# A change to a kernel

A Trainium2 kernel in raw Bass. Each change is traced through the code before it is run; then its result is given, and at the end why.

## The inputs

From the reference program:

~~~python
kernel_name = 'mk_xattn_seq_d1_seqx_r4_c5e457'
~~~

The reference program's inputs, by name, type and shape:

~~~text
x: float32 [4, 512, 512]
ctx_2048: float32 [4, 64, 512]
mask_Bx1xSxS2_ff0: float32 [4, 1, 512, 64]
L0_xattn_Wq: float32 [512, 512]
L0_xattn_bq: float32 [512]
L0_xattn_Wk: float32 [512, 128]
L0_xattn_bk: float32 [128]
L0_xattn_Wv: float32 [512, 128]
L0_xattn_bv: float32 [128]
L0_xattn_Wo: float32 [512, 512]
L0_xattn_bo: float32 [512]
L0_xattn_gamma: float32 [512]
L0_xattn_beta: float32 [512]
~~~

## The kernel

This version passes the check below. Parts that the changes do not touch are left out, as marked.

~~~python
from contextlib import ExitStack
import numpy as np
import concourse.bass as bass
from concourse import mybir
ALU = mybir.AluOpType
ACT = mybir.ActivationFunctionType
AX = mybir.AxisListType
F32 = mybir.dt.float32
F32R = mybir.dt.float32r
BF16 = mybir.dt.bfloat16
P = 128
B, L, S, D = 4, 512, 64, 512
NH, KVH = 32, 8
HD = D // NH
NC = D // P
HPC = NH // NC
KPC = KVH // NC
PAIRS = HPC // 2
GRP = NH // KVH
BLK = 32
NB = L // BLK
EPS = 1e-6
SCALE = 0.25
C_MASK, C_SPREAD = 0, P
C_ROUNDED = C_SPREAD + NC * P
C_ID, C_MAX = C_ROUNDED, C_ROUNDED + P
C_SUM = C_MAX + PAIRS * P
C_HEAD = C_SUM + (NC + 2) * BLK
C_HALF = C_HEAD + GRP
C_ALL = C_HALF + 2
ITEMS = {
    "lead": ["Q0", "Q1", "Q2"],
    "first": ["Q3", "Q0", "Q1", "Q2", "R0", "R1", "R2", "R3"],
    "loop": ["Q3", "O0", "O1", "Q0", "Q1", "O2", "Q2", "O3", "R0", "R1", "R2", "R3"],
    "last": ["Q3", "O0", "O1", "O2", "O3", "R0", "R1", "R2", "R3"],
}
BEFORE = len(ITEMS["lead"]) + len(ITEMS["first"])
PER_LOOP = len(ITEMS["loop"])
def item(b, name, part):
    at = ITEMS[part].index(name)
    if part == "lead":
        return at
    if part == "first":
        return len(ITEMS["lead"]) + at
    return PER_LOOP * b - PER_LOOP + BEFORE + at
def bank_of(name, part):
    return item(1, name, part) % 2
def cross_attention(nc, x_t, x_n, ctx_t, mask_t, wq, bq, wk, bk, wv, bv, wo, bo, gamma, beta, consts, out):
    with ExitStack() as ctx:
        def sb(name, shape, dt=F32):
            return ctx.enter_context(nc.sbuf_tensor(name, shape, dt))
        def sem(name):
            return ctx.enter_context(nc.semaphore(name))
        const = sb("const", [P, C_ALL])
        const_r = sb("const_r", [P, C_ROUNDED], F32R)
        ctx_sb = sb("ctx_sb", [P, NC, B * S])
        wk_sb = sb("wk_sb", [P, NC, P])
        wv_sb = sb("wv_sb", [P, NC, P])
        bq_sb = sb("bq_sb", [P, NC])
        bk_sb = sb("bk_sb", [P, 1])
        bv_sb = sb("bv_sb", [P, P])
        bo_sb = sb("bo_sb", [P, D])
        gamma_sb = sb("gamma_sb", [P, D])
        beta_sb = sb("beta_sb", [P, D])
        wq_hi = sb("wq_hi", [P, NC, D], F32R)
        wq_lo = sb("wq_lo", [P, NC, D], F32R)
        wo_hi = sb("wo_hi", [P, NC, D], F32R)
        wo_lo = sb("wo_lo", [P, NC, D], F32R)
        xt_raw = sb("xt_raw", [P, NC, L])
# ... lines 70 to 77 left out
        v_blk = sb("v_blk", [P, KVH, 2, HD])
# ... lines 79 to 82 left out
        blk_max = sb("blk_max", [P, PAIRS, NB])
        oth_max = sb("oth_max", [P, PAIRS, NB])
        tok_max = sb("tok_max", [P, PAIRS, NB])
        max_rest = sb("max_rest", [P, PAIRS, NB])
        max_cols = sb("max_cols", [P, NB, BLK], BF16)
        max_rows = sb("max_rows", [P, L], BF16)
        neg_pick = sb("neg_pick", [P, PAIRS * P], BF16)
        probs = sb("probs", [P, 2, PAIRS, L])
# ... lines 91 to 96 left out
        res_x = sb("res_x", [P, NC, D])
        y = sb("y", [P, NC, D])
        stats = sb("stats", [P, NC, 6])
        mean_var = sb("mean_var", [P, NC, 2])
        var_eps = sb("var_eps", [P, NC])
        rstd = sb("rstd", [P, NC])
        eps = sb("eps", [P, 1])
        neg_half = sb("neg_half", [P, 1])
        ps_s = ctx.enter_context(nc.psum_tensor("ps_s", [P, PAIRS, L], F32))
        ps_o = ctx.enter_context(nc.psum_tensor("ps_o", [P, L], F32))
        ps_z = ctx.enter_context(nc.psum_tensor("ps_z", [P, L], F32))
# ... lines 108 to 114 stand in the diff
        res_in = [sem(f"res_in{t}") for t in range(NC)]
        x_in = [sem(f"x_in{k}") for k in range(NC)]
        mask_in = sem("mask_in")
# ... lines 118 to 123 stand in the diff
        rep_done = sem("rep_done")
        rep_copied_a = sem("rep_copied_a")
        rep_copied_d = sem("rep_copied_d")
        v_done = sem("v_done")
        v_copied = sem("v_copied")
        wq_hi_ready = sem("wq_hi_ready")
        wq_lo_ready = sem("wq_lo_ready")
        wo_hi_ready = sem("wo_hi_ready")
        wo_lo_ready = sem("wo_lo_ready")
        x_hi_ready = sem("x_hi_ready")
        x_lo_ready = sem("x_lo_ready")
# ... lines 135 to 146 left out
        exp_done = sem("exp_done")
        pv_done = sem("pv_done")
        o_copied = sem("o_copied")
        z_read = sem("z_read")
        rsum_hi_done = sem("rsum_hi_done")
        rsum_ready = sem("rsum_ready")
        item_done = sem("item_done")
        last_out_done = sem("last_out_done")
        q_read = sem("q_read")
        q_hi_done = sem("q_hi_done")
        norm_done = sem("norm_done")
# ... lines 158 to 160 left out
        res_ready = sem("res_ready")
        resid_done = sem("resid_done")
        stats_done = sem("stats_done")
# ... lines 164 to 167 left out
        scaled = sem("scaled")
        y_ready = sem("y_ready")
        end_y_ready = sem("end_y_ready")
        pick = o_hi[:, 0:KVH * P // L, :].rearrange("p c n -> p (c n)")
        block = ctx.enter_context(nc.Block())
        def row(a):
            return a.rearrange("(o n) -> o n", o=1)
        @block.sync
# ... lines 176 to 185 stand in the diff
            for t in range(NC):
                sp.dma_start(res_x[:, t, :], wo[t * P:(t + 1) * P, :]).then_inc(res_in[t], 16)
            def store(bt, t):
                sp.wait_ge(y_ready, 4 * bt + t + 1)
                sp.dma_start(out[bass.ds((bt * NC + t) * P, P), :], y[:, t, :]).then_inc(y_dma[t], 16)
            def load_next(b):
                sp.wait_ge(x_lo_ready, 4 * b + 4)
                for k in range(NC):
                    sp.dma_start(xt_raw[:, k, :], x_t[b + 1, k] if isinstance(b, int) else
                                 x_t[bass.ds(b + 1, 1), k].rearrange("o p n -> (o p) n")).then_inc(x_in[k], 16)
                sp.wait_ge(mask_ready, b + 1)
                for h in range(2):
# ... lines 198 to 209 stand in the diff
                    for t in range(NC):
                        store(b - 1, t)
            load_next(0)
            tails(0, "first")
            with sp.Fori(1, B - 1) as b:
# ... lines 215 to 234 stand in the diff
                        pe.wait_ge(x_lo_ready, 4 * b + k + 1)
                    wh = wq_hi[:, k, c * P:(c + 1) * P]
                    wl = wq_lo[:, k, c * P:(c + 1) * P]
                    mm(dst, wh, x_hi[:, k, :], start=k == 0, stop=False)
                    mm(dst, wh, x_lo[:, k, :], start=False, stop=False)
                    last = mm(dst, wl, x_hi[:, k, :], start=False, stop=k == NC - 1)
                last.then_inc(item_done, 1)
            def spread_item(bt, c, bank, free=None, second=0):
                pe.wait_ge(rsum_ready, bt + 1 + second)
                if free:
                    pe.wait_ge(*free)
# ... lines 246 to 255 stand in the diff
                if free:
                    pe.wait_ge(*free)
                pe.wait_ge(o_lo_ready, 4 * bt + 4)
                for c in range(NC):
                    last = out_products(ps_w[:, bank, :], c, t)
                last.then_inc(item_done, 1)
            def scores(b, c):
# ... lines 263 to 267 left out
                for j in range(PAIRS):
                    if j % 2 == 0 and not (isinstance(i, int) and i == 0):
                        pe.wait_ge(exp_done, 2 * i - 1 + j // 2)
                    kv, g = KPC * c + j // 2, 2 * (j % 2)
                    q = q_parts[:, c % 2, j // 2, :]
                    mm(ps_s[:, j, :], k_blk[:, 0, kv, g:g + 2, :], q, start=True, stop=False, skip_group_check=True)
                    mm(ps_s[:, j, :], k_blk[:, 1, kv, g:g + 2, :], q, start=False, stop=False, skip_group_check=True)
                    last = mm(ps_s[:, j, :], const_r[:, C_MASK:C_MASK + P], mask_parts[:],
                              start=False, stop=True, skip_group_check=True)
# ... lines 277 to 310 stand in the diff
            last.then_inc(kt_done, 1)
            def v_item(half):
                if half == 0:
                    pe.wait_ge(v_in, 2 * 16)
                else:
                    pe.wait_ge(v_copied, 1)
                for b in (2 * half, 2 * half + 1):
                    for k in range(NC):
                        for h in range(2):
                            last = mm(ps_z[h * S:(h + 1) * S, b * P:(b + 1) * P], ctx_sb[:, k, b * S:(b + 1) * S],
                                      wv_sb[:, k, :], start=k == 0, stop=k == NC - 1)
                last.then_inc(v_done, 1)
            def replicate(half):
                for part, parts in enumerate((kt_hi, kt_lo)):
                    if half == 0:
                        pe.wait_ge(kt_split, part + 1)
                    elif part:
                        pe.wait_ge(rep_copied_d, 1)
                    else:
                        pe.wait_ge(rep_copied_a, 1)
                    for i in range(KVH // 2):
                        kv = half * KVH // 2 + i
                        last = mm(ps_s[:, 2 * part + i // 2, (i % 2) * B * S:(i % 2 + 1) * B * S],
                                  pick[:, kv * P:(kv + 1) * P], parts[:], start=True, stop=True)
# ... lines 335 to 342 stand in the diff
            def pair_of_steps(b, part):
                tail = part == "loop"
                scores(b + 1, 0)
                q_item(b + 1, 1, bank_of("Q1", part), (resid_done, 4 * b - 2) if tail else None)
                if tail:
# ... lines 348 to 370 stand in the diff
            def iteration(b, part):
                tail = part != "first"
                scores(b, 2)
# ... lines 374 to 381 stand in the diff
                if part != "last":
# ... lines 383 to 390 stand in the diff
                    pair_of_steps(b, part)
            pair_of_steps(-1, "lead")
            iteration(0, "first")
            pe.wait_ge(wo_lo_ready, NC)
            with pe.Fori(1, B - 1) as b:
# ... lines 396 to 426 stand in the diff
                go(x_hi[:, k, :], xt_raw[:, k, :], ACT.Copy).then_inc(x_hi_ready, 1)
            def mask_round(b):
                act.wait_ge(mask_in, 32 * (b + 1))
                go(mask_parts[0:S, :], mask_raw[0:S, :], ACT.Copy)
                go(mask_rnd[S:P, :], mask_raw[S:P, :], ACT.Copy).then_inc(mask_rounded, 1)
            def q_high(b, c, n, bank):
                act.wait_ge(item_done, n + 1)
                for h in range(2):
                    r = slice(h * 64, h * 64 + 64)
                    go(q_parts[r, c % 2, h, :], ps_w[r, bank, :], ACT.Identity,
                       bias=bq_sb[r, c:c + 1]).then_inc(q_hi_done, 1)
            def exps(b, c):
                for g in range(2):
                    act.wait_ge(shifted, 2 * (4 * b + c) + g + 1)
                    go(probs[:, c % 2, 2 * g:2 * g + 2, :], ps_s[:, 2 * g:2 * g + 2, :], ACT.Exp).then_inc(exp_done, 1)
            def copy_out(b, c, again):
# ... lines 443 to 445 left out
                go(o_sb[:, c, :], ps_o[:], ACT.Copy).then_inc(o_copied, 1)
            def rsum_high(b):
                act.wait_ge(z_read, b + 1)
                go(rsum_hi[:, 0, :], rsum[:, 0, :], ACT.Copy).then_inc(rsum_hi_done, 1)
            def o_high(bt, c):
                act.wait_ge(norm_done, 4 * bt + c + 1)
                go(o_hi[:, c, :], o_sb[:, c, :], ACT.Copy).then_inc(o_hi_ready, 1)
            def scale(bt, t):
                act.wait_ge(gamma_done, 4 * bt + t + 1)
                act.wait_ge(rstd_done, 4 * bt + t + 1)
                go(y[:, t, :], y[:, t, :], ACT.Copy, scale=rstd[:, t:t + 1]).then_inc(scaled, 1)
            act.wait_ge(zeroed, 4)
            go(var_eps[:, 0:1], eps[:], ACT.Exp)
            act.wait_ge(const_in, 16)
            go(pick.rearrange("p (h o d) -> p h o d", h=KVH, d=HD),
               const[:, C_ID:C_ID + P].rearrange("p (h o d) -> p h o d", h=KVH, o=1).broadcast_to([P, KVH, P // HD, HD]),
               ACT.Copy).then_inc(pick_ready, 1)
            for k in range(NC):
                x_high(0, k)
            def copy_hi(half):
                act.wait_ge(rep_done, half + 1)
                kv = slice(half * KVH // 2, (half + 1) * KVH // 2)
# ... lines 468 to 479 stand in the diff
                exps(b + 1, 0)
                if part != "lead":
                    copy_out(b, 3, again=tail)
                if tail:
                    scale(b - 1, 1)
                if part != "lead":
                    rsum_high(b)
                q_high(b + 1, 2, item(b, "Q2", part), bank_of("Q2", part))
                exps(b + 1, 1)
                if part != "lead":
                    o_high(b, 0)
                    o_high(b, 1)
                copy_out(b + 1, 0, again=part != "lead")
                if tail:
                    scale(b - 1, 2)
                if part != "lead":
                    o_high(b, 2)
                    o_high(b, 3)
                if tail:
                    scale(b - 1, 3)
            def iteration(b, part):
                tail = part != "first"
                q_high(b, 3, item(b, "Q3", part), bank_of("Q3", part))
                exps(b, 2)
                copy_out(b, 1, again=tail)
                if part != "last":
# ... lines 506 to 509 left out
                    q_high(b + 1, 0, item(b, "Q0", part), bank_of("Q0", part))
                exps(b, 3)
                copy_out(b, 2, again=tail)
                if tail:
                    scale(b - 1, 0)
                if part == "first":
                    for k in range(NC):
                        act.wait_ge(res_in[k], 16)
                        go(wo_hi[:, k, :], res_x[:, k, :], ACT.Copy).then_inc(wo_hi_ready, 1)
                if part != "last":
                    pair_of_steps(b, part)
            pair_of_steps(-1, "lead")
            iteration(0, "first")
            with act.Fori(1, B - 1) as b:
                iteration(b, "loop")
# ... lines 525 to 535 left out
        def _(dve):
            v = nc.vector
            def q_low(b, c, bank):
                for h in range(2):
                    r, o = slice(h * 64, h * 64 + 64), slice(64 - h * 64, 128 - h * 64)
                    dve.wait_ge(q_hi_done, 2 * (4 * b + c) + h + 1)
                    last = v.scalar_tensor_tensor(q_parts[o, c % 2, h, :], ps_w[r, bank, :], bq_sb[r, c:c + 1],
                                                  q_parts[r, c % 2, h, :].bitcast(F32), ALU.add, ALU.subtract)
                last.then_inc(q_read, 1)
            def maxima(b, c, tile=None):
                i = 4 * b + c
                cols = max_cols[:, :, 0:3 * PAIRS].rearrange("p n (j e) -> p j n e", e=3)
                for g in range(2):
                    dve.wait_ge(scores_done, 2 * i + g + 1)
                    if tile and g == 0:
                        dve.wait_ge(stats_done, 4 * tile[0] + tile[1] + 1)
                    v.tensor_reduce(blk_max[:, 2 * g:2 * g + 2, :], ps_s[:, 2 * g:2 * g + 2, :].rearrange(
                        "p j (n r) -> p j n r", r=BLK), AX.X, ALU.max, apply_transpose=True).then_inc(max_done, 1)
                    if tile and g == 0:
                        mean_of(tile[1])
# ... lines 556 to 573 left out
            def reciprocals(b, tile=None, chunks=NC, second=0):
                dve.wait_ge(pv_done, 4 * b + chunks)
                if tile:
                    dve.wait_ge(stats_done, 4 * tile[0] + tile[1] + 1)
                v.reciprocal(rsum[:, second, :], ps_z[:]).then_inc(z_read, 1)
                if tile:
                    mean_of(tile[1])
            def split_reciprocals(b, second):
                dve.wait_ge(z_read, b + 1 + second)
                v.tensor_copy(rsum_hi[:, second, :], rsum[:, second, :]).then_inc(rsum_hi_done, 1)
                dve.wait_ge(rsum_hi_done, b + 1 + second)
                v.tensor_tensor(rsum_lo[:, second, :], rsum[:, second, :], rsum_hi[:, second, :].bitcast(F32),
# ... lines 586 to 589 left out
            def normalise(b, c, part, tile=None):
                dve.wait_ge(item_done, item(b, f"R{c}", part) + 1)
                dve.wait_ge(o_copied, 4 * b + c + 1)
                if tile:
                    dve.wait_ge(stats_done, 4 * tile[0] + tile[1] + 1)
                v.tensor_tensor(o_sb[:, c, :], ps_w[:, bank_of(f"R{c}", part), :], o_sb[:, c, :],
                                ALU.mult).then_inc(norm_done, 1)
# ... lines 597 to 613 stand in the diff
                dve.wait_ge(resid_done, 4 * bt + t + 1)
# ... lines 615 to 623 stand in the diff
                v.tensor_copy(wq_hi[:, k, :], y[:, k, :]).then_inc(wq_hi_ready, 1)
                dve.wait_ge(wq_hi_ready, k + 1)
                v.tensor_tensor(wq_lo[:, k, :], y[:, k, :], wq_hi[:, k, :].bitcast(F32), ALU.subtract).then_inc(wq_lo_ready, 1)
            def copy_lo(half):
                dve.wait_ge(rep_done, half + 1)
                kv = slice(half * KVH // 2, (half + 1) * KVH // 2)
                v.tensor_copy(k_rep[:, :, 1, kv, :].rearrange("p b h s -> p h b s"),
                              ps_s[:, 2:4, :].rearrange("p k (e b s) -> p (k e) b s", e=2, b=B)).then_inc(rep_copied_d, 1)
            def v_copy(half):
                dve.wait_ge(v_done, half + 1)
                b = slice(2 * half, 2 * half + 2)
                v.tensor_tensor(v_rows[:, b, :], ps_z[:].rearrange("p (b n) -> p b n", b=B)[:, b, :],
# ... lines 636 to 642 stand in the diff
            v.tensor_copy(kt_hi[:], kt[:]).then_inc(kt_split, 1)
            dve.wait_ge(kt_split, 1)
            v.tensor_tensor(kt_lo[:], kt[:], kt_hi[:].bitcast(F32), ALU.subtract).then_inc(kt_split, 1)
            wq_split(2)
            copy_lo(0)
            wq_split(3)
            copy_lo(1)
            dve.wait_ge(zeroed, 2)
            mask_low(0)
            q_low(0, 0, bank_of("Q0", "lead"))
            def pair_of_steps(b, part):
                tail = part == "loop"
                maxima(b + 1, 0, (b - 1, 1) if tail else None)
                q_low(b + 1, 1, bank_of("Q1", part))
                if part == "lead":
                    dve.wait_ge(v_in, 2 * 16)
                    v_copy(0)
                if tail:
                    times_gamma(b - 1, 1)
                    residual(b - 1, 2, part)
                    statistics(b - 1, 2)
                if part != "lead":
                    reciprocals(b, (b - 1, 2) if tail else None)
                maxima(b + 1, 1)
                q_low(b + 1, 2, bank_of("Q2", part))
                if part == "lead":
                    v_copy(1)
                if tail:
                    residual(b - 1, 3, part)
                    times_gamma(b - 1, 2)
                    statistics(b - 1, 3)
                if part != "lead":
                    normalise(b, 0, part, (b - 1, 3) if tail else None)
                    normalise(b, 1, part)
                    if tail:
                        times_gamma(b - 1, 3)
                    normalise(b, 2, part)
                    normalise(b, 3, part)
            def iteration(b, part):
                tail = part != "first"
                maxima(b, 2)
                q_low(b, 3, bank_of("Q3", part))
                if tail:
                    residual(b - 1, 0, part)
                    statistics(b - 1, 0)
                maxima(b, 3, (b - 1, 0) if tail else None)
                if part != "last":
                    mask_low(b + 1)
                if tail:
                    residual(b - 1, 1, part)
                    times_gamma(b - 1, 0)
                if part != "last":
                    q_low(b + 1, 0, bank_of("Q0", part))
                if tail:
                    statistics(b - 1, 1)
                if part != "last":
                    pair_of_steps(b, part)
            pair_of_steps(-1, "lead")
            iteration(0, "first")
            with dve.Fori(1, B - 1) as b:
                iteration(b, "loop")
            iteration(B - 1, "last")
            b = B - 1
            reciprocals(b, (b - 1, 1), chunks=3)
            split_reciprocals(b, 0)
# ... lines 708 to 716 stand in the diff
            split_reciprocals(b, 1)
            times_gamma(b - 1, 1)
            normalise(b, 3, "last")
            times_gamma(b - 1, 2)
# ... lines 721 to 735 stand in the diff
            def k_blocks(b, c):
                kv = slice(KPC * c, KPC * (c + 1))
                head = const[:, C_HEAD:C_HEAD + GRP].rearrange("p (o g r) -> p o g r", o=1, r=1).broadcast_to([P, KPC, GRP, S])
                for part in range(2):
                    src = k_rep[:, b, part, kv, :] if isinstance(b, int) else \
                        k_rep[:, bass.ds(b, 1), part, kv, :].rearrange("p o h s -> p (o h) s")
                    last = gp.tensor_tensor(k_blk[:, part, kv, :, :],
                                            src.rearrange("p h (o s) -> p h o s", o=1).broadcast_to([P, KPC, GRP, S]),
                                            head, ALU.mult)
                last.then_inc(k_ready, 1)
            def v_blocks(b):
                src = v_rows[:, b, :] if isinstance(b, int) else v_rows[:, bass.ds(b, 1), :].rearrange("p o n -> p (o n)")
                half = const[:, C_HALF:C_HALF + 2].rearrange("p (o h r) -> p o h r", o=1, r=1).broadcast_to([P, KVH, 2, HD])
                gp.tensor_tensor(v_blk[:], src.rearrange("p (k o d) -> p k o d", k=KVH, o=1).broadcast_to([P, KVH, 2, HD]),
                                 half, ALU.mult).then_inc(v_ready, 1)
            def x_low(b, k):
                pool.wait_ge(x_hi_ready, 4 * b + k + 1)
                gp.tensor_tensor(x_lo[:, k, :], xt_raw[:, k, :], x_hi[:, k, :].bitcast(F32), ALU.subtract).then_inc(x_lo_ready, 1)
            def rsum_low(b):
                pool.wait_ge(rsum_hi_done, b + 1)
                gp.tensor_tensor(rsum_lo[:, 0, :], rsum[:, 0, :], rsum_hi[:, 0, :].bitcast(F32), ALU.subtract).then_inc(rsum_ready, 1)
# ... lines 757 to 765 stand in the diff
                gp.tensor_tensor(var_eps[:, t:t + 1], mean_var[:, t, 1:2], eps[:], ALU.add).then_inc(eps_done, 1)
                pool.wait_ge(eps_done, m)
                gp.tensor_tensor(rstd[:, t:t + 1], var_eps[:, t:t + 1], neg_half[:], ALU.pow).then_inc(rstd_done, 1)
            def add_beta(bt, t):
                pool.wait_ge(scaled, 4 * bt + t + 1)
                gp.tensor_tensor(y[:, t, :], y[:, t, :], beta_sb[:], ALU.add).then_inc(y_ready, 1)
            gp.memset(max_cols[:], 0.0).then_inc(zeroed, 1)
# ... lines 773 to 779 stand in the diff
                if c % 2 == 0:
                    pool.wait_ge(rep_copied_a, 1 + c // 2)
                    pool.wait_ge(rep_copied_d, 1 + c // 2)
                if c == 2:
# ... lines 784 to 789 stand in the diff
            def blocks(b, c):
                pool.wait_ge(scores_done, 8 * b + 2 * c + 2)
                k_blocks(b + 1, c)
            def pair_of_steps(b, part):
                tail = part == "loop"
                blocks(b, 2)
                if tail:
                    inv_std(b - 1, 1)
                    add_beta(b - 1, 1)
                pool.wait_ge(pv_done, 4 * b + 4)
                v_blocks(b + 1)
                rsum_low(b)
# ... lines 802 to 812 stand in the diff
                if tail:
                    add_bo(b - 1, 0)
                    add_bo(b - 1, 1)
                if part != "last":
                    blocks(b, 0)
                if part != "last":
                    for k in range(NC):
                        x_low(b + 1, k)
                    blocks(b, 1)
                if tail:
# ... lines 823 to 828 stand in the diff
                        pool.wait_ge(wo_hi_ready, k + 1)
                        gp.tensor_tensor(wo_lo[:, k, :], res_x[:, k, :], wo_hi[:, k, :].bitcast(F32),
                                         ALU.subtract).then_inc(wo_lo_ready, 1)
                if part != "last":
                    pair_of_steps(b, part)
            iteration(0, "first")
            with pool.Fori(1, B - 1) as b:
                iteration(b, "loop")
# ... lines 837 to 856 stand in the diff
    c[r, C_ID + r] = 1
    for j in range(PAIRS):
        for h in range(2):
            for part in range(3):
                c[64 * h + 3 * j + part, C_MAX + j * P + 64 * h:C_MAX + j * P + 64 * (h + 1)] = -1
    for part in range(2):
        for h in range(2):
            c[part * S + np.arange(S), C_MASK + h * S + np.arange(S)] = 1
    for chunk in range(NC):
        for pair in range(PAIRS):
            for h in range(2):
                row, col = BLK * pair + 2 * chunk + h, BLK * pair + HD * h
                c[row, C_SPREAD + chunk * P + col:C_SPREAD + chunk * P + col + HD] = 1
        for m in range(BLK):
            head = slice(S * (m % 2), S * (m % 2 + 1))
            if m % 8 // 2 == chunk:
                c[head, C_SUM + chunk * BLK + m] = 1
            if m % 8 // 2 >= NC - 2:
                c[head, C_SUM + NC * BLK + m] = 1
            c[head, C_SUM + (NC + 1) * BLK + m] = 1
# ... lines 877 to 881 left out
def kernel(x, ctx_2048, mask_Bx1xSxS2_ff0, L0_xattn_Wq, L0_xattn_bq, L0_xattn_Wk, L0_xattn_bk, L0_xattn_Wv,
# ... lines 883 to 886 left out
    arrays = {
        "x_t": x.transpose(0, 2, 1).reshape(B, NC, P, L),
        "x_n": x.reshape(B * L, D),
# ... lines 890 to 892 left out
        "bq": np.asarray(L0_xattn_bq).reshape(NC, P).T,
        "wk": np.asarray(L0_xattn_Wk),
        "bk": np.asarray(L0_xattn_bk).reshape(P, 1),
        "wv": np.asarray(L0_xattn_Wv),
        "bv": np.asarray(L0_xattn_bv),
# ... lines 898 to 911 left out
~~~

## The check

Each version is built for the chip and then run in the instruction-level simulator with its race detector on. The run must end, and the outputs must be finite and agree with the reference within bounds. A version can fail by a data race, a semaphore race, a deadlock, NaN or inf, wrong values, a read of memory that it has not written, or a refusal by the build. The simulator fills memory that was never written with NaN and refuses most reads of bytes that still belong to an earlier tile.

## Change 1, to the kernel above

~~~diff
--- before.py
+++ after.py
@@ -108,7 +108,8 @@
         ps_w = ctx.enter_context(nc.psum_tensor("ps_w", [P, 2, L], F32))
         k_in = sem("k_in")
         const_in = sem("const_in")
-        bias_in = sem("bias_in")
+        bk_in = sem("bk_in")
+        bq_in = sem("bq_in")
         v_in = sem("v_in")
         vec_in = sem("vec_in")
         y_dma = [sem(f"y_dma{t}") for t in range(NC)]
@@ -118,6 +119,7 @@
         zeroed = sem("zeroed")
         pick_ready = sem("pick_ready")
         const_rounded = sem("const_rounded")
+        neg_pick_ready = sem("neg_pick_ready")
         kt_done = sem("kt_done")
         kt_added = sem("kt_added")
         kt_split = sem("kt_split")
@@ -176,10 +178,14 @@
         def _(sp):
             sp.dma_start(ctx_sb[:], ctx_t).then_inc(k_in, 16)
             sp.dma_start(const[:], consts).then_inc(const_in, 16)
+            sp.dma_start(bk_sb[:], bk).then_inc(bk_in, 16)
             for k in range(NC):
                 sp.dma_start(xt_raw[:, k, :], x_t[0, k]).then_inc(x_in[k], 16)
+            sp.dma_start(bq_sb[:], bq).then_inc(bq_in, 16)
             for h in range(2):
                 sp.dma_start(mask_raw[h * S:(h + 1) * S, :], mask_t[0]).then_inc(mask_in, 16)
+            sp.dma_start(wv_sb[:], wv.rearrange("(k p) n -> p k n", p=P)).then_inc(v_in, 16)
+            sp.dma_start(bv_sb[:], row(bv).broadcast_to([P, P])).then_inc(v_in, 16)
             sp.dma_start(bo_sb[:], row(bo).broadcast_to([P, D])).then_inc(vec_in, 16)
             sp.dma_start(gamma_sb[:], row(gamma).broadcast_to([P, D])).then_inc(vec_in, 16)
             sp.dma_start(beta_sb[:], row(beta).broadcast_to([P, D])).then_inc(vec_in, 16)
@@ -198,12 +204,15 @@
                     sp.dma_start(mask_raw[h * S:(h + 1) * S, :], mask_t[b + 1] if isinstance(b, int) else
                                  mask_t[bass.ds(b + 1, 1)].rearrange("o p n -> (o p) n")).then_inc(mask_in, 16)
             def tails(b, part):
+                if part == "last":
+                    sp.wait_ge(x_lo_ready, 4 * b + 4)
                 for t in range(NC):
-                    if part != "first":
+                    if part == "first":
+                        sp.wait_ge(wo_lo_ready, t + 1)
+                    elif part == "loop":
                         sp.wait_ge(resid_done, 4 * b - 4 + t + 1)
-                    else:
-                        sp.wait_ge(wo_lo_ready, t + 1)
-                    sp.dma_start(res_x[:, t, :], x_n[bass.ds((b * NC + t) * P, P), :]).then_inc(res_in[t], 16)
+                    place = xt_raw if part == "last" else res_x
+                    sp.dma_start(place[:, t, :], x_n[bass.ds((b * NC + t) * P, P), :]).then_inc(res_in[t], 16)
                     if part == "loop":
                         store(b - 1, t)
                 if part == "last":
@@ -215,20 +224,23 @@
                 load_next(b)
                 tails(b, "loop")
             tails(B - 1, "last")
-            for t in range(NC - 1):
+            for t in range(2):
                 store(B - 1, t)
-            sp.wait_ge(end_y_ready, 1)
-            sp.dma_start(out[(B * NC - 1) * P:B * NC * P, :], y[:, NC - 1, :]).then_inc(y_dma[NC - 1], 16)
+            for t in range(2, NC):
+                sp.wait_ge(end_y_ready, t - 1)
+                sp.dma_start(out[((B - 1) * NC + t) * P:((B - 1) * NC + t + 1) * P, :], y[:, t, :]).then_inc(y_dma[t], 16)
             for t in range(NC):
                 sp.wait_ge(y_dma[t], 16 * (B + 1))
         @block.tensor
         def _(pe):
             mm = nc.tensor.matmul
-            def q_item(b, c, bank, free=None):
+            def q_item(b, c, bank, free=None, halfway=None):
                 dst = ps_w[:, bank, :]
                 if free:
                     pe.wait_ge(*free)
                 for k in range(NC):
+                    if halfway and k == 2:
+                        halfway()
                     if c == 0:
                         if isinstance(b, int) and b == 0:
                             pe.wait_ge(wq_lo_ready, k + 1)
@@ -246,10 +258,10 @@
                 sel = const_r[:, C_SPREAD + c * P:C_SPREAD + (c + 1) * P]
                 mm(ps_w[:, bank, :], sel, rsum_hi[:, second, :], start=True, stop=False)
                 mm(ps_w[:, bank, :], sel, rsum_lo[:, second, :], start=False, stop=True).then_inc(item_done, 1)
-            def out_products(dst, c, t):
+            def out_products(dst, c, t, first=True):
                 oh = o_hi[:, c, t * P:(t + 1) * P]
                 ol = o_lo[:, c, t * P:(t + 1) * P]
-                mm(dst, oh, wo_hi[:, c, :], start=c == 0, stop=False, skip_group_check=True)
+                mm(dst, oh, wo_hi[:, c, :], start=first and c == 0, stop=False, skip_group_check=True)
                 mm(dst, oh, wo_lo[:, c, :], start=False, stop=False, skip_group_check=True)
                 return mm(dst, ol, wo_hi[:, c, :], start=False, stop=c == NC - 1, skip_group_check=True)
             def out_item(bt, t, bank, free=None):
@@ -277,34 +289,45 @@
                     if j % 2 == 1:
                         last.then_inc(scores_done, 1)
             def shift(b, c):
+                if isinstance(b, int) and b == 0 and c == 0:
+                    pe.wait_ge(neg_pick_ready, 1)
                 pe.wait_ge(max_ready, 4 * b + c + 1)
                 for j in range(PAIRS):
                     last = mm(ps_s[:, j, :], neg_pick[:, j * P:(j + 1) * P], max_rows[:],
                               start=False, stop=True, skip_group_check=True)
                     if j % 2 == 1:
                         last.then_inc(shifted, 1)
-            def values(b, c, split=False):
+            def outputs(b, c):
                 i = 4 * b + c
                 pe.wait_ge(exp_done, 2 * i + 2)
                 if not (isinstance(i, int) and i == 0):
                     pe.wait_ge(o_copied, i)
                 if c == 0:
                     pe.wait_ge(v_ready, b + 1)
-                    if isinstance(b, int) and b == 0:
-                        pe.wait_ge(v_copied, 2)
-                    if not isinstance(b, int) or b > 0:
-                        pe.wait_ge(z_read, b)
+                for j in range(PAIRS):
+                    mm(ps_o[BLK * j:BLK * (j + 1), :], v_blk[:, KPC * c + j // 2, :, :], probs[:, c % 2, j, :],
+                       start=True, stop=True)
+            def sums(b, c, split=False):
+                if c == 0 and isinstance(b, int) and b == 0:
+                    pe.wait_ge(v_copied, 2)
+                elif c == 0:
+                    pe.wait_ge(z_read, b)
                 if split and c == 3:
                     pe.wait_ge(z_read, b + 1)
                 rows = c + 2 if split and c >= 2 else c
-                for j in range(PAIRS):
-                    mm(ps_o[BLK * j:BLK * (j + 1), :], v_blk[:, KPC * c + j // 2, :, :], probs[:, c % 2, j, :],
-                       start=True, stop=True)
                 for j in range(PAIRS):
                     last = mm(ps_z[BLK * j:BLK * (j + 1), :], const[:, C_SUM + rows * BLK:C_SUM + (rows + 1) * BLK],
                               probs[:, c % 2, j, :], start=c == 0 or split and c == 3,
                               stop=c == NC - 1 or split and c == 2, skip_group_check=True)
                 last.then_inc(pv_done, 1)
+            def shift_with_values(b, c, before, split=False):
+                last_step = (b, c - 1) if c else (b - 1, NC - 1)
+                if before:
+                    outputs(*last_step)
+                shift(b, c)
+                if not before:
+                    outputs(*last_step)
+                sums(*last_step, split)
             pe.wait_ge(k_in, 2 * 16)
             for k in range(NC):
                 last = mm(ps_o[:, 0:B * S], wk_sb[:, k, :], ctx_sb[:, k, :], start=k == 0, stop=k == NC - 1)
@@ -335,8 +358,7 @@
                 last.then_inc(rep_done, 1)
             pe.wait_ge(pick_ready, 1)
             replicate(0)
-            q_item(0, 0, bank_of("Q0", "lead"))
-            replicate(1)
+            q_item(0, 0, bank_of("Q0", "lead"), halfway=lambda: replicate(1))
             pe.wait_ge(const_rounded, 1)
             pe.wait_ge(rep_copied_a, 2)
             pe.wait_ge(rep_copied_d, 2)
@@ -348,23 +370,28 @@
                     out_item(b - 1, 2, bank_of("O2", part))
                 elif part == "lead":
                     v_item(0)
-                shift(b + 1, 0)
-                if part != "lead":
-                    values(b, 3)
+                if part == "lead":
+                    shift(b + 1, 0)
+                else:
+                    shift_with_values(b + 1, 0, before=not tail)
                 scores(b + 1, 1)
                 q_item(b + 1, 2, bank_of("Q2", part))
                 if tail:
                     out_item(b - 1, 3, bank_of("O3", part), (resid_done, 4 * b - 1))
                 elif part == "lead":
                     v_item(1)
-                shift(b + 1, 1)
+                if not tail:
+                    shift_with_values(b + 1, 1, before=True)
+                else:
+                    shift(b + 1, 1)
                 if part == "loop":
                     spread_item(b, 0, bank_of("R0", part), (q_read, 4 * b + 7))
                     spread_item(b, 1, bank_of("R1", part), (resid_done, 4 * b))
+                    outputs(b + 1, 0)
+                    sums(b + 1, 0)
                 elif part == "first":
                     spread_item(b, 0, bank_of("R0", part))
                     spread_item(b, 1, bank_of("R1", part), (q_read, 4 * b + 7))
-                values(b + 1, 0)
                 if part != "lead":
                     spread_item(b, 2, bank_of("R2", part), (norm_done, 4 * b + 1))
                     spread_item(b, 3, bank_of("R3", part), (norm_done, 4 * b + 2))
@@ -374,8 +401,7 @@
                 q_item(b, 3, bank_of("Q3", part), (norm_done, 4 * b - 1) if tail else None)
                 if tail:
                     out_item(b - 1, 0, bank_of("O0", part))
-                shift(b, 2)
-                values(b, 1)
+                shift_with_values(b, 2, before=not tail)
                 scores(b, 3)
                 if tail:
                     out_item(b - 1, 1, bank_of("O1", part))
@@ -383,8 +409,7 @@
                     q_item(b + 1, 0, bank_of("Q0", part), (resid_done, 4 * b - 3) if tail else None)
                 else:
                     out_item(b - 1, 2, bank_of("O2", part), (resid_done, 4 * b - 3))
-                shift(b, 3)
-                values(b, 2, split=part == "last")
+                shift_with_values(b, 3, before=not tail, split=part == "last")
                 if part == "last":
                     out_item(b - 1, 3, bank_of("O3", part), (resid_done, 4 * b - 2))
                 else:
@@ -396,31 +421,35 @@
                 iteration(b, "loop")
             iteration(B - 1, "last")
             b = B - 1
-            values(b, 3, split=True)
+            def start_tile(t):
+                pe.wait_ge(res_ready, 4 * b + t + 1)
+                mm(ps_s[:, t, :], const[:, C_ID:C_ID + P], xt_raw[:, t, :], start=True, stop=False, skip_group_check=True)
+            pe.wait_ge(exp_done, 8 * B)
+            start_tile(0)
+            outputs(b, 3)
+            sums(b, 3, split=True)
             spread_item(b, 0, bank_of("R0", "last"), (resid_done, 4 * b - 1))
             spread_item(b, 1, bank_of("R1", "last"), (resid_done, 4 * b))
+            start_tile(1)
             spread_item(b, 2, bank_of("R2", "last"), (norm_done, 4 * b + 1))
-            pe.wait_ge(exp_done, 8 * B)
+            start_tile(2)
+            start_tile(3)
             for c in range(NC):
-                if c == 3:
-                    spread_item(b, 3, bank_of("R3", "last"), (norm_done, 4 * b + 2), second=1)
                 if c in (0, 3):
                     pe.wait_ge(end_lo_ready, 1 + c // 3)
                 else:
                     pe.wait_ge(o_lo_ready, 4 * b + c)
                 for t in range(NC):
-                    last = out_products(ps_s[:, t, :], c, t)
+                    last = out_products(ps_s[:, t, :], c, t, first=False)
                     if c == 3:
                         last.then_inc(last_out_done, 1)
+                    if c == 2 and t == 0:
+                        spread_item(b, 3, bank_of("R3", "last"), (norm_done, 4 * b + 2), second=1)
         @block.scalar
         def _(act):
             act.dma_start(wk_sb[:], wk.rearrange("(k p) n -> p k n", p=P)).then_inc(k_in, 16)
-            act.dma_start(bk_sb[:], bk).then_inc(bias_in, 16)
             for k in range(NC):
                 act.dma_start(y[:, k, :], wq[k * P:(k + 1) * P, :]).then_inc(y_dma[k], 16)
-            act.dma_start(bq_sb[:], bq).then_inc(bias_in, 16)
-            act.dma_start(wv_sb[:], wv.rearrange("(k p) n -> p k n", p=P)).then_inc(v_in, 16)
-            act.dma_start(bv_sb[:], row(bv).broadcast_to([P, P])).then_inc(v_in, 16)
             go = nc.scalar.activation
             def x_high(b, k):
                 act.wait_ge(x_in[k], 16 * (b + 1))
@@ -468,12 +497,12 @@
                 go(k_rep[:, :, 0, kv, :].rearrange("p b h s -> p h b s"),
                    ps_s[:, 0:2, :].rearrange("p k (e b s) -> p (k e) b s", e=2, b=B), ACT.Copy).then_inc(rep_copied_a, 1)
             copy_hi(0)
-            go(const_r[:], const[:, 0:C_ROUNDED], ACT.Copy)
+            go(const_r[:], const[:, 0:C_ROUNDED], ACT.Copy).then_inc(const_rounded, 1)
+            copy_hi(1)
             mask_round(0)
-            copy_hi(1)
-            go(neg_pick[:], const[:, C_MAX:C_MAX + PAIRS * P], ACT.Copy).then_inc(const_rounded, 1)
-            act.wait_ge(bias_in, 2 * 16)
+            act.wait_ge(bq_in, 16)
             q_high(0, 0, item(0, "Q0", "lead"), bank_of("Q0", "lead"))
+            go(neg_pick[:], const[:, C_MAX:C_MAX + PAIRS * P], ACT.Copy).then_inc(neg_pick_ready, 1)
             def pair_of_steps(b, part):
                 tail = part == "loop"
                 q_high(b + 1, 1, item(b, "Q1", part), bank_of("Q1", part))
@@ -597,17 +626,12 @@
                 if tile:
                     mean_of(tile[1])
             def residual(bt, t, part, tile=None):
-                if part == "end":
-                    dve.wait_ge(last_out_done, t + 1)
-                    proj = ps_s[:, t, :]
-                else:
-                    dve.wait_ge(item_done, item(bt + 1, f"O{t}", part) + 1)
-                    proj = ps_w[:, bank_of(f"O{t}", part), :]
+                dve.wait_ge(item_done, item(bt + 1, f"O{t}", part) + 1)
                 dve.wait_ge(res_ready, 4 * bt + t + 1)
                 dve.wait_ge(y_dma[t], 16 * (bt + 1))
                 if tile:
                     dve.wait_ge(stats_done, 4 * tile[0] + tile[1] + 1)
-                v.tensor_tensor(y[:, t, :], proj, res_x[:, t, :], ALU.add).then_inc(resid_done, 1)
+                v.tensor_tensor(y[:, t, :], ps_w[:, bank_of(f"O{t}", part), :], res_x[:, t, :], ALU.add).then_inc(resid_done, 1)
                 if tile:
                     mean_of(tile[1])
             def statistics(bt, t):
@@ -615,9 +639,11 @@
                 v.bn_stats(stats[:, t, :], y[:, t, :]).then_inc(stats_done, 1)
             def mean_of(t):
                 v.bn_aggr(mean_var[:, t, :], stats[:, t, :]).then_inc(mean_done, 1)
-            def times_gamma(bt, t):
+            def times_gamma(bt, t, src=y):
                 dve.wait_ge(mean_done, 4 * bt + t + 1)
-                v.scalar_tensor_tensor(y[:, t, :], y[:, t, :], mean_var[:, t, 0:1], gamma_sb[:],
+                if src is not y:
+                    dve.wait_ge(y_dma[t], 16 * (bt + 1))
+                v.scalar_tensor_tensor(y[:, t, :], src[:, t, :], mean_var[:, t, 0:1], gamma_sb[:],
                                        ALU.subtract, ALU.mult).then_inc(gamma_done, 1)
             def wq_split(k):
                 dve.wait_ge(y_dma[k], 16)
@@ -636,7 +662,7 @@
                                 bv_sb[:].rearrange("p (o n) -> p o n", o=1).broadcast_to([P, 2, P]), ALU.add).then_inc(v_copied, 1)
             wq_split(0)
             wq_split(1)
-            dve.wait_ge(bias_in, 2 * 16)
+            dve.wait_ge(bk_in, 16)
             dve.wait_ge(kt_done, 1)
             v.tensor_scalar(kt[:], ps_o[:, 0:B * S], bk_sb[:], SCALE, ALU.add, ALU.mult).then_inc(kt_added, 1)
             dve.wait_ge(kt_added, 1)
@@ -708,9 +734,9 @@
             residual(b - 1, 2, "last")
             residual(b - 1, 3, "last")
             normalise(b, 0, "last")
-            statistics(b - 1, 2)
             normalise(b, 1, "last")
             end_low(b, 0)
+            statistics(b - 1, 2)
             normalise(b, 2, "last", (b - 1, 2))
             statistics(b - 1, 3)
             reciprocals(b, (b - 1, 3), second=1)
@@ -721,15 +747,19 @@
             end_low(b, 3)
             times_gamma(b - 1, 3)
             for t in range(NC):
-                residual(b, t, "end", (b, t - 1) if t else None)
-                statistics(b, t)
+                dve.wait_ge(last_out_done, t + 1)
                 if t:
-                    times_gamma(b, t - 1)
+                    dve.wait_ge(stats_done, 4 * b + t)
+                v.bn_stats(stats[:, t, :], ps_s[:, t, :]).then_inc(stats_done, 1)
+                if t:
+                    mean_of(t - 1)
+                    times_gamma(b, t - 1, src=ps_s)
             dve.wait_ge(stats_done, 4 * b + 4)
             mean_of(3)
-            times_gamma(b, 3)
-            dve.wait_ge(scaled, 4 * b + 4)
-            v.tensor_tensor(y[:, 3, :], y[:, 3, :], beta_sb[:], ALU.add).then_inc(end_y_ready, 1)
+            times_gamma(b, 3, src=ps_s)
+            for t in (2, 3):
+                dve.wait_ge(scaled, 4 * b + t + 1)
+                v.tensor_tensor(y[:, t, :], y[:, t, :], beta_sb[:], ALU.add).then_inc(end_y_ready, 1)
         @block.gpsimd
         def _(pool):
             gp = nc.gpsimd
@@ -757,9 +787,9 @@
             def o_low(bt, c):
                 pool.wait_ge(o_hi_ready, 4 * bt + c + 1)
                 gp.tensor_tensor(o_lo[:, c, :], o_sb[:, c, :], o_hi[:, c, :].bitcast(F32), ALU.subtract).then_inc(o_lo_ready, 1)
-            def add_bo(bt, t):
+            def add_bo(bt, t, place=res_x):
                 pool.wait_ge(res_in[t], 16 * (bt + 2))
-                gp.tensor_tensor(res_x[:, t, :], res_x[:, t, :], bo_sb[:], ALU.add).then_inc(res_ready, 1)
+                gp.tensor_tensor(place[:, t, :], place[:, t, :], bo_sb[:], ALU.add).then_inc(res_ready, 1)
             def inv_std(bt, t):
                 m = 4 * bt + t + 1
                 pool.wait_ge(mean_done, m)
@@ -773,7 +803,7 @@
             gp.memset(oth_max[:], 0.0).then_inc(zeroed, 1)
             gp.memset(eps[:], EPS).then_inc(zeroed, 1)
             gp.memset(neg_half[:], -0.5).then_inc(zeroed, 1)
-            for k in range(NC):
+            for k in range(3):
                 x_low(0, k)
             pool.wait_ge(const_in, 16)
             for c in range(NC):
@@ -784,6 +814,8 @@
                     pool.wait_ge(v_copied, 1)
                     v_blocks(0)
                 k_blocks(0, c)
+                if c == 0:
+                    x_low(0, 3)
             pool.wait_ge(v_copied, 2)
             pool.wait_ge(zeroed, 4)
             pool.wait_ge(vec_in, 3 * 16)
@@ -802,11 +834,13 @@
                 if tail:
                     inv_std(b - 1, 2)
                 blocks(b, 3)
-                for c in range(NC):
+                o_low(b, 0)
+                if tail:
+                    inv_std(b - 1, 3)
+                for c in range(1, NC):
                     o_low(b, c)
                 if tail:
                     add_beta(b - 1, 2)
-                    inv_std(b - 1, 3)
                     add_beta(b - 1, 3)
             def iteration(b, part):
                 tail = part != "first"
@@ -823,6 +857,10 @@
                     add_bo(b - 1, 2)
                     add_bo(b - 1, 3)
                     inv_std(b - 1, 0)
+                if part == "last":
+                    for t in range(NC):
+                        add_bo(b, t, xt_raw)
+                if tail:
                     add_beta(b - 1, 0)
                 else:
                     for k in range(NC):
@@ -837,20 +875,18 @@
             iteration(B - 1, "last")
             b = B - 1
             inv_std(b - 1, 1)
-            add_bo(b, 0)
-            add_bo(b, 1)
+            o_low(b, 1)
             inv_std(b - 1, 2)
-            o_low(b, 1)
             o_low(b, 2)
             inv_std(b - 1, 3)
-            add_bo(b, 2)
-            add_bo(b, 3)
             for t in (1, 2, 3):
                 add_beta(b - 1, t)
-            for t in range(NC):
-                inv_std(b, t)
-                if t:
-                    add_beta(b, t - 1)
+            inv_std(b, 0)
+            inv_std(b, 1)
+            add_beta(b, 0)
+            inv_std(b, 2)
+            add_beta(b, 1)
+            inv_std(b, 3)
 def constants():
     c = np.zeros((P, C_ALL), np.float32)
     r = np.arange(P)
~~~

### Trace

1. The hunks, in order.
- Semaphores: `bias_in` is split into `bk_in` and `bq_in`; `neg_pick_ready` is new.
- SP start: `bk`, `bq`, `wv` and `bv` move to the SP queue.
- `tails`: the last batch loads `x_n` into `xt_raw` after `x_lo_ready`, without the `resid_done` wait, still on `res_in[t]`. The end stores for t=2,3 wait on `end_y_ready`.
- PE: `q_item` gets `halfway`, and `out_products` gets `first`. `values` is split into `outputs` (ps_o) and `sums` (ps_z), joined by `shift_with_values`. `start_tile` puts the residual into ps_s through the identity, and R3 moves.
- ACT: the DMAs are gone, and `const_rounded` and `neg_pick` are reordered.
- DVE: the end residual is gone. `bn_stats` and `times_gamma` read ps_s, and `statistics(b-1,2)` moves. Two tiles get beta on DVE.
- Pool: `x_low(0,3)` moves, `add_bo` takes a place, and the `inv_std`, `o_low` and `add_beta` orders change.

2. Bias and weights. `bk_in` gets one +16, and DVE waits 16 before `kt`. `bq_in` gets one +16, and ACT waits 16 before `q_high(0,0)`. DVE's `q_low` reads `bq_sb` only after `q_hi_done`. `v_in` totals 32 and its waits are for 32. No wait takes a partial count.

3. `tails`, by hand.
- b=0: `res_in[t]` goes from 16 (wo) to 32.
- b=1: it reaches 48, issued after `resid_done` 1+t.
- b=2: it reaches 64, issued after `resid_done` 5+t.
- b=3: it reaches 80, now into `xt_raw`. Pool's `add_bo(3,t,xt_raw)` waits 16*5=80, so the totals agree.

4. Is `xt_raw` free for b=3? `x_lo_ready` 16 means all four `x_low(3,k)` are done, and each had waited for `x_hi_ready`. Both readers are finished, so the bytes are free.

5. Is `res_in[t]` free for b=3? The removed wait was `sp.wait_ge(resid_done, 4 * b - 4 + t + 1)`, at b=3 the value 9+t. That is `residual(2,t)`, which waits `res_ready` 9+t. That comes from `add_bo(2,t)`, which had waited `res_in[t]` >= 64. The old DMA for b=3 was therefore issued only after the wait for 64 had passed.

6. The new order needs another path from that wait, or from the landing of the b=2 DMA, to the b=3 issue.
- `x_lo_ready` 16 comes from `x_low(b + 1, k)` in Pool's iteration(2). The `add_bo` calls of that iteration are `add_bo(1,·)`, waiting for 48. `add_bo(2,0)` stands in iteration(3).
- SP's last wait in `tails(2,"loop")` is `store(1,3)`, `y_ready` 8, from `add_beta(1,3)` in Pool's iteration(2). It comes ahead of `add_bo(2,0)` on Pool.
- `load_next(2)` waits on `x_lo_ready` 12 and on `mask_ready`, and neither involves `res_in` at 64.
No printed wait on SP covers the landing of the b=2 DMA or Pool's wait for 64.

7. The consequence, at t=3. `res_in[3]` is 48. SP issues `x_n` batch 2 into `res_x[:,3]`, passes `y_ready` 8, stores, finds `x_lo_ready` at 16, and issues batch 3 into `xt_raw[:,3]` on the same `res_in[3]`. Both carry +16. Pool's `pool.wait_ge(res_in[t], 16 * (bt + 2))` for bt=2 needs 64, and increments of either transfer can supply it. The Trainium skill's DMA page says that two DMAs in flight sharing a semaphore can satisfy the wait before the first has landed, and that one issuing engine gives no FIFO completion. In likely timing the first lands long before, but nothing orders it. The same holds for t=0..2. Behind it lies an unordered read of `res_x` by `add_bo(2,t)`.

8. Do other repeated DMA semaphores have such a gap? `x_in[k]` reloads follow `x_lo_ready`, which implies the earlier wait. `y_dma[t]` stores follow `y_ready`, which follows DVE's `y_dma` wait; for the end, `times_gamma(..., src=ps_s)` adds `dve.wait_ge(y_dma[t], 16 * (bt + 1))`, 64 = wq plus three stores. These two are consumed before each reuse, unlike `res_in`.

9. `halfway`. `replicate(1)` runs before k=2 and needs `rep_copied_a` 1 and `rep_copied_d` 1. DVE reaches `copy_lo(0)` after `wq_split(2)`, neither of which needs Q0. No cycle. `neg_pick_ready` is waited on in `shift(0,0)`, reached in the lead with b+1=0 as an int.

10. `outputs` and `sums`. In the lead, `outputs(0,0)` needs `exp_done` 2 and `v_ready` 1, and `sums(0,0)` needs `v_copied` 2. DVE gives the latter after `maxima(0,1)` and `q_low(0,2)`, whose `q_high` follows `exps(0,0)`, already shifted. In "first", `sums(1,0)` needs `z_read` 1, given before `maxima(1,1)`. In the loop, shift goes first and the values follow, with the same waits. The split gives c=2 through `shift_with_values(3,3)` and c=3 at the end. No circular wait appears.

11. The end on PE. `start_tile(0)` follows `exp_done` 32, so every exp has read ps_s. Bank t gets `start=True` over all 128 partitions, then twelve products without start; the bits are set, so they add. `const` and `xt_raw` are both F32. Each bank's last product increments `last_out_done`, and DVE waits t+1. PE's next bank differs from the one DVE reads.

12. The end on Pool and DVE. Does `mean_of(3)` of the last batch overwrite `mean_var[3]` while `inv_std(2,3)` reads it? `times_gamma(3,1)` waits `y_dma[1]` 64, whose store needed `y_ready` 10, and that `add_beta(2,1)` follows `inv_std(2,3)` on Pool. Ordered. `y_ready` reaches 14, so stores 0 and 1 pass at 13 and 14; the two DVE increments give `end_y_ready` 1 and 2. The `o_lo_ready` value for c=1 is 13, from `o_low(3,1)`, placed before `inv_std(2,2)`, so it waits on nothing later. ACT's end lines are left out.

13. Weighing. Arithmetic, banks and deadlock close. The fault is `res_in[t]`: the removed `resid_done` wait was the only printed order between Pool's wait for 64 and the next transfer's increments. The missing order exists on every schedule, though a mistimed value is improbable. The forecast is a semaphore race on `res_in`, reported ahead of any data race on `res_x`.

Verdict before the run: it fails with a semaphore race (chance of passing: 27 in 100).

### Result

The version failed with a semaphore race.

~~~text
SemaphoreRace: SP (I-217) increments semaphore 110:res_in0 from 64 to 80 and is not ordered after Pool (I-2255)'s wait for it >= 64, which can be met by SP (I-135) (incremented it to 64) and also by this update: on hardware the wait may pass after either.
~~~

## Trying a fix

Steps 5 to 7 found this: SP's I-217 is the b=3 load taking `res_in0` from 64 to 80, I-135 the b=2 load, I-2255 Pool's `add_bo(2, 0)` wait. `res_ready` at 9+t, raised after that wait, supplies the missing order for all four t.

~~~diff
--- before.py
+++ after.py
@@ -212,4 +212,6 @@
                     elif part == "loop":
                         sp.wait_ge(resid_done, 4 * b - 4 + t + 1)
+                    else:
+                        sp.wait_ge(res_ready, 4 * b - 4 + t + 1)
                     place = xt_raw if part == "last" else res_x
                     sp.dma_start(place[:, t, :], x_n[bass.ds((b * NC + t) * P, P), :]).then_inc(res_in[t], 16)
~~~

`add_bo(2, t)` raises `res_ready` to 9+t only after its wait for 64, so each b=3 increment now follows that wait. The b=2 loads are already issued and Pool reaches these four calls before `add_bo(3, 0, xt_raw)`, so no cycle is expected. `res_x` is not refilled at b=3, so `resid_done` is unneeded. The main risk is a second fault in the rewritten ending that the first report hid. Chance of passing: 84 in 100.

The patched version passed the check.

The run confirms that waiting for `res_ready` 9+t closes the reported race and that no second fault stood behind it; the patched version was not run on a chip. It cures the fault. It gives up an overlap: batch 3's loads into the free `xt_raw` now wait for batch 2's `add_bo`. Counting them on `x_in[t]`, to 80, would keep it, since `x_lo_ready` 16 follows ACT's waits for 64; untested.

## Why change 1 failed

The rule that decides the case: for a wait for at least a count, an increment that the wait did not count is safe when it is ordered after the wait, or after the increments that the wait counted. Batch 3's was ordered after neither. Before the change, `resid_done` reached SP only through DVE's `res_ready` wait, and so protected the semaphore's count as well as the bytes of `res_x`.

A chip is exposed too. The Trainium skill's DMA page says that two DMAs in flight on one semaphore can fill a count before the first has landed, so `add_bo(2,t)` could read stale `res_x`. That needs batch 2 still in flight when batch 3's increments arrive, which is improbable here; not run.

The trace in hindsight. The forecast was right. Steps 5 and 6 decided it: the first follows the removed wait back to Pool's wait, and the second finds no other printed path. One line of step 1 is too broad: it says of ACT that "the DMAs are gone", but only those of `bk`, `bq`, `wv` and `bv` left, while `wk` and `wq` are still loaded from ACT; nothing later rests on it. The unordered read of `res_x` in step 7 is a consequence of the same fault, and the patched version does not have it. Its pass also supports the closings in steps 8 to 12. Step 12 left ACT's end lines open because they are not printed.

To carry over. When a DMA is redirected to a new buffer and its old buffer-free wait is dropped, check whether that wait also ordered the DMA's semaphore increments after an earlier wait on the same semaphore, or after the increments which that earlier wait counts; if it did, and the DMA still increments that semaphore and that earlier wait does not count it, one of these two orders must come from elsewhere.
